# A change to a kernel

A Trainium2 kernel in Tile. Each change is traced through the code before it is run; then its result is given, and at the end why.

## The inputs

From the reference program:

~~~python
kernel_name = 'mk_macaron_d2_jaxref_r8_3ea459'
~~~

The reference program's inputs, by name, type and shape:

~~~text
L0_attn_hidden_states: float32 [4, 512, 256]
L0_attn_Wq: float32 [256, 256]
L0_attn_Wk: float32 [256, 256]
L0_attn_Wv: float32 [256, 256]
L0_attn_Wo: float32 [256, 256]
L0_ffn_wq_gate: int32 [704, 256]
L0_ffn_s_gate: float32 [704]
L0_ffn_wq_up: int32 [704, 256]
L0_ffn_s_up: float32 [704]
L0_ffn_wq_down: int32 [256, 704]
L0_ffn_s_down: float32 [256]
L1_attn_Wq: float32 [256, 256]
L1_attn_Wkv: float32 [256, 128]
L1_attn_Wo: float32 [256, 256]
L1_attn_bo: float32 [256]
L1_ffn_w1: float32 [704, 256]
L1_ffn_w2: float32 [704, 256]
L1_ffn_w3: float32 [256, 704]
~~~

## The kernel

This version passes the check below.

~~~python
from contextlib import ExitStack
import numpy as np
import concourse.bass as bass
import concourse.tile as tile
from concourse import mybir
from concourse.masks import make_identity
from concourse._compat import with_exitstack
F32 = mybir.dt.float32
FR = mybir.dt.float32r
BF = mybir.dt.bfloat16
I32 = mybir.dt.int32
AF = mybir.ActivationFunctionType
ALU = mybir.AluOpType
AX = mybir.AxisListType
PSUM = bass.MemoryType.PSUM
NB = 4
T = 512
NC = 4
D = 256
HID = 704
NMT = 11
EPS_LN = 1e-5
EPS_Q = 1e-8
PLAN = {
    "lnw": 0.1082, "dw": 0.02, "va": -3.2452, "w1": (3.23, 5.1402, 5.278, 5.8437), "la": 10.0549, "lo": 17.0054,
    "F000": (-4.7797, -3.9955, 0.5991, 0.627), "F010": (-2.4824, -1.3829, 0.446, 0.02),
    "F020": (-1.3638, -1.0988, 0.2537, 0.02), "F030": (0.0651, 4.5821, 0.553, 0.052),
    "F001": (5.6832, 7.2392, 0.5108, 0.5201), "F100": (8.4901, 9.5646, 0.227, -0.008),
    "F011": (10.2798, 11.8688, 0.4612, -0.091), "F110": (12.6033, 13.3522, 0.4119, -0.0508),
    "F021": (13.7131, 15.2214, 0.2194, 0.6814), "F120": (16.1663, 17.4558, 0.1237, 0.057),
    "F031": (17.7427, 19.2089, 0.1794, 0.3572), "F130": (20.6648, 21.4405, 0.097, 0.191),
    "F101": (22.2359, 24.7912, 0.25, 0.0563), "F111": (25.133, 28.5272, 0.2253, 0.559),
    "F121": (30.9876, 31.9389, 0.3174, 0.35), "F131": (32.8792, 34.4424, 0.45, -0.035),
    "q": (-5.4943, -4.6753, -4.4887, -3.8, -3.9803, -3.4013),
    "q0": (-2.5968, -2.298, -2.236, -1.8988, -1.881, -2.3597),
    "q1": (-0.825, -0.405, -0.485, 0.081, -0.5019, 0.7836), "fill0": -1.2442, "fill": 0.044,
    "p1": (0.0178, 1.0178), "p10": (-1.1381, -0.5831), "p11": (-0.4778, -0.4629), "p2": (-0.0092, 0.9501),
    "post": (4.1583, 4.2211), "f2": 0.0459,
}
NEG = -1e30
AFTER = mybir.DependencyInfo(mybir.DependencyClass.Sync, mybir.DependencyReason.DATA)
FLOOR = -3e38
NMM, NSC, NOV = 3, 4, 1
NP, NTMP, NRT, NH, NH5 = 6, 4, 4, 5, 1
VS = 17
@with_exitstack
def macaron(ctx, tc, x, gu0, wd0, s0, sd0, wa0, wq1, wkv1, wo1, bo1, gu1, wd1,
            cs, krow, qrow, out):
    nc = tc.nc
    V, S, G, PE, SY = nc.vector, nc.scalar, nc.gpsimd, nc.tensor, nc.sync
    con = ctx.enter_context(tc.tile_pool(name="con", bufs=1))
    wrk = ctx.enter_context(tc.tile_pool(name="wrk", bufs=2))
    drp = ctx.enter_context(tc.tile_pool(name="drp", bufs=2, space=bass.MemoryType.DRAM))
    pmm = ctx.enter_context(tc.tile_pool(name="pmm", bufs=NMM, space=PSUM))
    psc = ctx.enter_context(tc.tile_pool(name="psc", bufs=NSC, space=PSUM))
    pov = ctx.enter_context(tc.tile_pool(name="pov", bufs=NOV, space=PSUM))
    X = [con.tile([128, NC, D], F32, name=f"X{b}") for b in range(NB)]
    def load_x(b):
        for c2 in range(2) if b == 0 else ():
            SY.dma_start(X[b][:, 2 * c2:2 * c2 + 2], x[b, 256 * c2:256 * c2 + 256].rearrange("(c p) d -> p c d", p=128))
        if b:
            SY.dma_start(X[b], x[b].rearrange("(c p) d -> p c d", p=128))
    load_x(0)
    mxt = [con.tile([128, 128], F32, name=f"mxt{i}") for i in range(2)]
    for i in range(2):
        V.memset(mxt[i], 0.0)
    warm = con.tile([128, 1], F32, name="warm")
    G.memset(warm, 0.0)
    S.activation(warm, warm, AF.Silu)
    ident = con.tile([128, 128], F32, name="ident")
    make_identity(nc, ident)
    identb = con.tile([128, 128], BF, name="identb")
    V.tensor_copy(identb, ident)
    mask = con.tile([128, T], BF, name="mask")
    G.memset(mask, 0.0)
    G.affine_select(mask[:, T - 128:T], mask[:, T - 128:T], pattern=[[-1, 128]], compare_op=ALU.is_ge,
                    fill=NEG, base=0, channel_multiplier=1)
    maskT = con.tile([128, 128], BF, name="maskT")
    G.memset(maskT, 0.0)
    G.affine_select(maskT, maskT, pattern=[[1, 128]], compare_op=ALU.is_ge, fill=NEG,
                    base=0, channel_multiplier=-1)
    pw = con.tile([128, NC], F32, name="pw")
    G.memset(pw, -0.5)
    pw_ = pov.tile([128, T], F32, tag="o", name="pwarm")
    for i in range(32):
        PE.matmul(pw_[:, 0:256], mxt[0].bitcast(BF)[:, 0:128], mxt[0].bitcast(BF), start=True, stop=True)
    GU = [con.tile([128, 2, 2, HID], FR, name=f"GU{i}") for i in range(2)]
    WD = [con.tile([128, 6, D], FR, name=f"WD{i}") for i in range(2)]
    s0t = con.tile([128, 12], F32, name="s0t")
    sgh = con.tile([128, 6], F32, name="sgh")
    sgu = con.tile([128, 6], F32, name="sgu")
    su2 = con.tile([128, 6], F32, name="su2")
    sdt = con.tile([128, D], F32, name="sdt")
    H2 = HID // 2
    def shift(i, dst, w):
        if i:
            S.activation(dst, w, AF.Copy, bias=-128.0)
        else:
            V.tensor_scalar(dst, w, -128.0, None, ALU.add)
    def load_ffn0():
        for h in range(2):
            for k in range(2):
                for i in range(2):
                    w = wrk.tile([128, T], I32, tag=("hh", "hl")[i], name=f"gus{k}{i}{h}", bufs=NH)[:, 0:H2]
                    (SY if i else S).dma_start(w, gu0[:, k, i, h * H2:h * H2 + H2])
                    shift(i, GU[0][:, k, i, h * H2:h * H2 + H2], w)
        SY.dma_start(s0t, s0)
        SY.dma_start(sdt, sd0.rearrange("(o d) -> o d", o=1).to_broadcast([128, D]))
        V.tensor_scalar(sgh, s0t[:, 0:6], 0.5, None, ALU.mult)
        V.tensor_scalar(su2, s0t[:, 6:12], 2.0, None, ALU.mult)
        V.tensor_tensor(sgu, s0t[:, 0:6], s0t[:, 6:12], ALU.mult)
        G.tensor_scalar(sdt, sdt, 0.25, None, ALU.mult)
        for k in range(3):
            w = wrk.tile([128, 2, D], I32, tag="P", name=f"wds{k}", bufs=NP)
            SY.dma_start(w, wd0[:, 2 * k:2 * k + 2])
            shift(0, WD[0][:, 2 * k:2 * k + 2], w)
    ab = con.tile([128, 12], F32, name="absum")
    sm = con.tile([128, 4], F32, name="abs3")
    thr = con.tile([128, 6], F32, name="thr")
    def ffn1_pieces():
        for i in range(2):
            for k in range(2):
                for h in range(2):
                    yield i, gu1[:, k, i, h * H2:h * H2 + H2], GU[1][:, k, i, h * H2:h * H2 + H2]
        for j in range(3):
            yield 2, wd1[:, 2 * j:2 * j + 2], WD[1][:, 2 * j:2 * j + 2]
    def piece(src, nm):
        n = int(np.prod(src.shape[1:]))
        w = wrk.tile([128, T], F32, tag="tmp", name=nm, bufs=NTMP)[:, 0:n]
        if len(src.shape) == 3:
            w = w.rearrange("p (k d) -> p k d", d=D)
        SY.dma_start(w, src)
        return w
    def load_ffn1():
        def sums(n, i, src):
            def f():
                if n == 0:
                    G.memset(ab, 0.0)
                w = piece(src, f"ws{n}")
                for k, v in enumerate([w] if n < 10 else [w[:, 0], w[0:64, 1]]):
                    S.activation(v, v, AF.Abs, accum_out=ab[0:v.shape[0], n + k:n + k + 1])
            return f
        def level():
            V.tensor_reduce(sm[:, 0:2], ab[:, 0:8].rearrange("p (i n) -> p i n", i=2), AX.X, ALU.add)
            V.tensor_reduce(sm[:, 2:3], ab[:, 8:12], AX.X, ALU.add)
            pg = pmm.tile([128, 512], F32, tag="mm", name="pgam")
            ones = wrk.tile([128, T], F32, tag="tmp", name="ones", bufs=NTMP)[:, 0:128]
            G.memset(ones, 1.0)
            PE.matmul(pg[:, 0:3], ones, sm[:, 0:3], start=True, stop=True)
            V.tensor_scalar(thr[:, 0:3], pg[:, 0:3], 1.0 / (HID * D), EPS_Q, ALU.mult, ALU.add)
            V.tensor_scalar(thr[:, 3:6], thr[:, 0:3], -0.5, None, ALU.mult)
            V.tensor_scalar(thr[:, 0:3], thr[:, 0:3], 0.5, None, ALU.mult)
        def quant(n, i, src, dst):
            def f():
                w = piece(src, f"wq{n}")
                G.tensor_scalar(dst, w, thr[:, 3 + i:4 + i], None, ALU.is_lt)
                V.scalar_tensor_tensor(dst, w, thr[:, i:i + 1], dst.bitcast(F32), ALU.is_gt, ALU.subtract)
            return f
        ps = list(ffn1_pieces())
        return ([sums(n, i, s) for n, (i, s, d) in enumerate(ps)] + [level] +
                [quant(n, i, s, d) for n, (i, s, d) in enumerate(ps)])
    def split(dst, src):
        S.copy(dst[0], src)
        G.tensor_tensor(dst[1], src, dst[0].bitcast(F32), ALU.subtract)
    cst = con.tile([128, 2, T], F32, name="cst")
    bot = con.tile([128, D], F32, name="bot")
    WA = {}
    ws0 = []
    def fetch_attn0(hs):
        if 0 in hs:
            SY.dma_start(cst, cs)
        for h in hs:
            w = wrk.tile([128, 2, D], F32, tag="P", name=f"wa0s{h}", bufs=NP)
            SY.dma_start(w, wa0[:, h])
            ws0.append(w)
    def load_attn0():
        WA[0] = []
        for h in range(4):
            if h == 3:
                fetch_attn0((3,))
            w = ws0[h]
            d = con.tile([128, 2, 2, D], FR, tag=f"wa{h}", name=f"wa0{h}", bufs=1)
            split([d[:, i] for i in range(2)], w)
            WA[0].append(d)
    def load_attn1(hs):
        if not WA.get(1):
            WA[1] = [None] * 4
            SY.dma_start(bot, bo1.rearrange("(o d) -> o d", o=1).to_broadcast([128, D]))
        for h in hs:
            src, n = ((wq1, D), (wkv1, 128), None, (wo1, D))[h]
            w = piece(src, f"w1s{h}") if n == D else wrk.tile([128, T], F32, tag="tmp", name=f"w1s{h}", bufs=NTMP)
            if n != D:
                w = w[:, 0:2 * n].rearrange("p (k d) -> p k d", d=n)
                SY.dma_start(w, src)
            d = con.tile([128, 2, 2, n], FR, tag=f"wa{h}", name=f"wa1{h}", bufs=1)
            split([d[:, i] for i in range(2)], w)
            WA[1][h] = d
    Qs = [con.tile([128, 4, T], BF, name=f"Qs{i}") for i in range(4)]
    Ks = [con.tile([128, 4, T], BF, name=f"Ks{i}") for i in range(4)]
    VA = [con.tile([128, NC, 16 * VS + 16], F32, name=f"VA{i}") for i in range(2)]
    def va_pads():
        for v in VA:
            G.memset(v, 0.0)
            G.memset(v[:, :, 0:16 * VS].rearrange("p c (h e) -> p c h e", e=VS)[:, :, :, 16:17], 1.0)
    def layernorm(b, tag, xt, nb, first=False, halves=False):
        o = {}
        xn = [None] * NC
        def stats(c0, n):
            mv = wrk.tile([128, NC, 2], F32, tag="mv", name=f"mv{tag}{c0}")[:, 0:n]
            rs = o["rs"] = wrk.tile([128, NC], F32, tag="rs", name=f"rs{tag}{c0}")[:, 0:n]
            for i in range(n):
                bs = wrk.tile([128, 6], F32, tag="bs", name=f"bs{tag}{c0 + i}", bufs=4)
                V.bn_stats(bs, X[b][:, c0 + i])
                V.bn_aggr(mv[:, i], bs)
            (V if first else G).tensor_scalar(rs, mv[:, :, 1], EPS_LN, None, ALU.add)
            mr = o["mr"] = wrk.tile([128, NC], F32, tag="mr", name=f"mr{tag}{c0}")[:, 0:n]
            if not first:
                G.tensor_scalar(mr, mv[:, :, 0], -1.0, None, ALU.mult)
            G.tensor_tensor(rs, rs, pw[:, 0:n], ALU.pow)
            if not first:
                G.tensor_tensor(mr, mr, rs, ALU.mult)
            o["mv"] = mv
        def half(c2):
            def f():
                cs2 = range(2 * c2, 2 * c2 + 2)
                if c2 == 0:
                    o["h"] = wrk.tile([128, 2, T], FR, tag=xt + "h", name=f"xh{tag}", bufs=nb)
                    o["l"] = wrk.tile([128, 2, T], FR, tag=xt + "l", name=f"xl{tag}", bufs=nb)
                if first or halves:
                    stats(2 * c2, 2)
                elif c2 == 0:
                    stats(0, NC)
                mv, rs, mr = o["mv"], o["rs"], o["mr"]
                for c in cs2:
                    i = c % 2 if first or halves else c
                    xn[c] = wrk.tile([128, D], F32, tag="xn", name=f"xn{tag}{c}", bufs=4)
                    if first:
                        V.tensor_scalar(xn[c], X[b][:, c], mv[:, i, 0:1], rs[:, i:i + 1], ALU.subtract, ALU.mult)
                    else:
                        S.activation(xn[c], X[b][:, c], AF.Identity, bias=mr[:, i:i + 1], scale=rs[:, i:i + 1])
                p = pmm.tile([128, 2, D], F32, tag="mm", name=f"lt{tag}{c2}")
                for k in range(2):
                    for c in cs2:
                        PE.transpose(p[:, k, c % 2 * 128:c % 2 * 128 + 128], xn[c][:, k * 128:(k + 1) * 128], ident)
                xh = o["h"][:, :, 256 * c2:256 * c2 + 256]
                S.copy(xh, p)
                V.tensor_tensor(o["l"][:, :, 256 * c2:256 * c2 + 256], p, xh.bitcast(F32), ALU.subtract)
            return f
        return [half(0), half(1)], o
    def ffn(L, b, tag, last=False, big=False, first=False):
        th, xo = layernorm(b, tag, "xf", 1, first)
        ho = {}
        def mtile(m):
            if big:
                p = psc.tile([128, T], F32, tag="s", name=f"p{tag}_{m}")
            else:
                p = pmm.tile([128, T], F32, tag="mm", name=f"p{tag}_{m}")
            n = 0
            for xx in (xo["h"], xo["l"]):
                for k in range(2):
                    w = GU[L][:, k].rearrange("p i h -> p (i h)")
                    PE.matmul(p, w[:, m:m + 128], xx[:, k], start=n == 0, stop=n == 3)
                    n += 1
            return p
        def act(i):
            def f():
                if i < 5:
                    hh = ho["h", i] = wrk.tile([128, T], FR, tag="hh", name=f"hh{tag}{i}", bufs=NH)
                    hl = ho["l", i] = wrk.tile([128, T], FR, tag="hl", name=f"hl{tag}{i}", bufs=NH)
                else:
                    h5 = ho["h", 5] = wrk.tile([128, T], FR, tag="h5", name=f"h5{tag}", bufs=NH5)
                if i < 5:
                    pg = mtile(128 * i)
                    pu = mtile(768 + 128 * i)
                    r = 128
                    g, u = pg, pu
                else:
                    p = mtile(640)
                    r = 64
                    g, u = p[0:64], p[64:128]
                t = wrk.tile([128, T], F32, tag="tmp", name=f"t{tag}_{i}", bufs=NTMP)[0:r]
                h = wrk.tile([128, T], F32, tag="tmp", name=f"h{tag}_{i}", bufs=NTMP)[0:r]
                if L == 0 and big:
                    S.activation(t, g, AF.Silu, scale=s0t[0:r, i:i + 1])
                    V.scalar_tensor_tensor(h, t, su2[0:r, i:i + 1], u, ALU.mult, ALU.mult)
                elif L == 0:
                    S.activation(t, g, AF.Tanh, scale=sgh[0:r, i:i + 1])
                    V.scalar_tensor_tensor(t, t, 1.0, g, ALU.add, ALU.mult)
                    if i < 5:
                        S.activation(h, u, AF.Copy, scale=sgu[:, i:i + 1])
                        G.tensor_tensor(h, t, h, ALU.mult)
                    else:
                        V.scalar_tensor_tensor(h, t, sgu[0:r, i:i + 1], u, ALU.mult, ALU.mult)
                else:
                    S.activation(t, g, AF.Tanh, scale=0.5)
                    V.scalar_tensor_tensor(h, t, 1.0, u, ALU.add, ALU.mult)
                if i < 5:
                    S.copy(hh, h)
                    (V if big and i % 2 or (first or last and big) and i > 2 else G).tensor_tensor(hl, h, hh.bitcast(F32), ALU.subtract)
                else:
                    S.copy(h5[0:64], h)
                    V.tensor_tensor(h5[64:128], h, h5[0:64].bitcast(F32), ALU.subtract)
            return f
        def down(c2):
            def f():
                p = pmm.tile([128, 2, D], F32, tag="mm", name=f"d{tag}_{c2}")
                for cc in range(2):
                    c = 2 * c2 + cc
                    ts = slice(c * 128, (c + 1) * 128)
                    lst = [("h", 5)] + [("h", i) for i in range(5)] + [("l", i) for i in range(5)]
                    for n, (l, i) in enumerate(lst):
                        PE.matmul(p[:, cc], ho[l, i][:, ts], WD[L][:, i], start=n == 0, stop=n == 10)
                xv = X[b][:, 2 * c2:2 * c2 + 2]
                if L == 0:
                    t = wrk.tile([128, 2, D], F32, tag="tmp", name=f"dt{tag}_{c2}", bufs=NTMP)
                    V.tensor_tensor(t, p, sdt.unsqueeze(1).to_broadcast([128, 2, D]), ALU.mult)
                    (V if first else G).tensor_tensor(xv, xv, t, ALU.add)
                else:
                    V.scalar_tensor_tensor(xv, p, 0.25, xv, ALU.mult, ALU.add)
                if last:
                    SY.dma_start(out[b, 256 * c2:256 * c2 + 256].rearrange("(c p) d -> p c d", p=128), xv)
            return f
        return th, [act(i) for i in ((0, 1, 2, 5, 3, 4) if first else (5, 0, 1, 2, 3, 4))], [down(0), down(1)]
    def attn(L, b, tag):
        quick = L == 0 and b == 0
        th, xo = layernorm(b, tag, "xa", 1, halves=quick)
        va = VA[b % 2]
        mr = 96 if L == 0 else 105
        def W(j):
            return [WA[L][j][:, i] for i in range(2)]
        def proj(j, m0, M, nm):
            w = W(j)
            p = pmm.tile([128, T], F32, tag="mm", name=nm)
            n = 0
            for i, xx in ((0, xo["h"]), (1, xo["h"]), (0, xo["l"])):
                for k in range(2):
                    PE.matmul(p[0:M], w[i][:, k, m0:m0 + M], xx[:, k], start=n == 0, stop=n == 5)
                    n += 1
            return p[0:M]
        def tmp(nm):
            return wrk.tile([128, T], F32, tag="rt", name=nm + tag, bufs=NRT)
        def parts(src, dr, nm, own=False, up=False, fast=False):
            M = src.shape[0]
            h, m, l = (2, 1, 0) if up else (0, 1, 2)
            pt = wrk.tile([128, 3, T], BF, tag="tb", name=nm + tag, bufs=2)[128 - M:128]
            r = src if own else tmp(nm + "r")[0:M]
            S.copy(pt[:, h], src)
            V.tensor_tensor(r, src, pt[:, h], ALU.subtract)
            S.copy(pt[:, m], r)
            (V if fast else G).tensor_tensor(pt[:, l], r, pt[:, m], ALU.subtract)
            SY.dma_start(dr.rearrange("i d h t -> (d h) i t"), pt)
        def fill(dst, dr, h0, which):
            ds = dr.rearrange("i d h t -> d i h t")[:, :, h0:h0 + 4]
            for r, q, k in ((0, 0, (1, 3)), (32, (1, 3), 2), (64, (0, 2), (0, 2))):
                i = q if which == "q" else k
                src = ds[:, i[0]:i[1]] if isinstance(i, tuple) else ds[:, i:i + 1].to_broadcast([16, 2, 4, T])
                SY.dma_start(dst[r:r + 32], src)
        def dram(nh, nm):
            return drp.tile([3, 16, nh, T], BF, tag=f"dr{nm}{nh}", name=f"dr{nm}{tag}")
        drs = {}
        def fills(g):
            def f():
                if b == 0:
                    kconst(g)
                fill(Qs[g], drs["q"], 4 * g, "q")
                if L == 0:
                    fill(Ks[g], drs["k"], 4 * g, "k")
                elif g == 0:
                    fill(Ks[b % 2], drs["k"], 0, "k")
            return f
        def rope(j, which):
            def f():
                pa = proj(j, 0, 128, f"pa{which}{tag}")
                pb = proj(j, 128, 128, f"pb{which}{tag}")
                t1, t2, t3, t4 = [tmp(f"r{which}{i}") for i in range(4)]
                cos, sin = cst[:, 0], cst[:, 1]
                V.tensor_tensor(t1, pa, cos, ALU.mult)
                V.tensor_tensor(t4, pa, sin, ALU.mult)
                V.tensor_tensor(t2, pb, sin, ALU.mult)
                V.tensor_tensor(t3, pb, cos, ALU.mult)
                G.tensor_tensor(t1, t1, t2, ALU.subtract)
                (V if quick else G).tensor_tensor(t3, t3, t4, ALU.add)
                dr = dram(16, which)
                parts(t1, dr[:, 0:8], f"ra{which}", True, which == "k")
                parts(t3, dr[:, 8:16], f"rc{which}", True, which == "k", quick)
                drs[which] = dr
            return f
        def q1():
            dr = dram(16, "q")
            for j in range(2):
                parts(proj(0, j * 128, 128, f"pq{j}{tag}"), dr[:, 8 * j:8 * j + 8], f"q{j}")
            drs["q"] = dr
        def k1():
            dr = dram(4, "k")
            kv = tmp("kv")
            S.copy(kv, proj(1, 0, 128, f"pk{tag}"))
            parts(kv[64:128], dr, "k", True, True)
            drs["k"] = dr
            p = pmm.tile([128, NC, 64], F32, tag="mm", name=f"pv{tag}")
            for c in range(NC):
                PE.transpose(p[:, c], kv[0:64, c * 128:(c + 1) * 128], ident[0:64, 0:64])
            dv = va[:, :, 0:4 * VS].rearrange("p c (h e) -> p c h e", e=VS)
            S.copy(dv[:, :, :, 0:16], p.rearrange("p c (h e) -> p c h e", e=16))
        def kconst(i):
            if L == 0:
                SY.dma_start(Ks[i][96:98], krow[6:8].unsqueeze(1).to_broadcast([2, 4, T]))
            else:
                if i < 2:
                    SY.dma_start(Ks[i][96:107], krow.unsqueeze(1).to_broadcast([11, 4, T]))
                SY.dma_start(Qs[i][96:105], qrow[:, 4 * i:4 * i + 4])
        def vproj(c2):
            def f():
                p = pmm.tile([128, 2, D], F32, tag="mm", name=f"pv{c2}{tag}")
                for cc in range(2):
                    ts = slice((2 * c2 + cc) * 128, (2 * c2 + cc + 1) * 128)
                    n = 0
                    for i, xx in ((0, xo["h"]), (1, xo["h"]), (0, xo["l"])):
                        for k in range(2):
                            PE.matmul(p[:, cc], xx[:, k, ts], W(2)[i][:, k], start=n == 0, stop=n == 5)
                            n += 1
                dv = va[:, 2 * c2:2 * c2 + 2, 0:16 * VS].rearrange("p c (h e) -> p c h e", e=VS)
                S.copy(dv[:, :, :, 0:16], p.rearrange("p c (h e) -> p c h e", e=16))
            return f
        def kst(g):
            return Ks[g] if L == 0 else Ks[b % 2]
        def pass1(g):
            Q, K = Qs[g], kst(g)
            def unit(c, hs, N):
                def f():
                    mx = mxt[g % 2][:, 0:16].rearrange("p (h c) -> p h c", h=4)
                    p = psc.tile([128, T], F32, tag="s", name=f"s1_{g}{c}{hs[0]}{tag}")
                    st = N
                    for i, h in enumerate(hs):
                        PE.matmul(p[:, i * st:i * st + N], Q[0:mr, h, c * 128:(c + 1) * 128],
                                  K[0:mr, h, 0:N], start=True, stop=True)
                    for i, h in enumerate(hs):
                        pi = p[:, i * st:i * st + N]
                        V.tensor_tensor_reduce(pi, pi, mask[:, T - N:T], 1.0, FLOOR, ALU.add, ALU.max,
                                               mx[:, h, c:c + 1])
                return f
            def fin():
                pt = pmm.tile([128, T], F32, tag="mm", name=f"mt{g}{tag}")
                PE.transpose(pt[:, 0:128], mxt[g % 2], ident)
                mt = wrk.tile([16, 2, 128], BF, tag="mt", name=f"mts{g}{tag}")
                V.tensor_scalar(mt[:, 0], pt[0:16, 0:128], -1.0, None, ALU.mult)
                V.scalar_tensor_tensor(mt[:, 1], pt[0:16, 0:128], -1.0, mt[:, 0], ALU.mult, ALU.subtract)
                for l in range(2):
                    SY.dma_start(Q[mr + l:mr + l + 1], mt[:, l])
            us = [unit(0, (0, 1, 2, 3), 128), unit(1, (0, 1), 256), unit(1, (2, 3), 256)]
            us += [unit(c, (h,), 128 * (c + 1)) for c in (2, 3) for h in range(4)]
            return us, fin
        co = {}
        def pass2(g):
            Q, K = Qs[g], kst(g)
            nr = mr + 2
            o = [None]
            def steep(h):
                return L == 1 and g == 0 and h == 0
            pt = {}
            def expo(kc, hs):
                def f():
                    N = T - 128 * kc
                    n = len(hs)
                    P = wrk.tile([128, T], F32, tag="P", name=f"P{g}{kc}{hs[0]}{tag}", bufs=NP)
                    P = P[:, 0:n * N].rearrange("p (h n) -> p h n", h=n)
                    p = psc.tile([128, T], F32, tag="s", name=f"s2_{g}{kc}{hs[0]}{tag}")
                    for i, h in enumerate(hs):
                        PE.matmul(p[:, i * N:i * N + N], K[0:nr, h, kc * 128:(kc + 1) * 128],
                                  Q[0:nr, h, kc * 128:T], start=True, stop=not steep(h))
                        if steep(h):
                            PE.matmul(p[:, i * N:i * N + 128], identb, maskT, start=False, stop=True)
                        pt[kc, h] = P[:, i]
                    pt["last"] = S.activation(P, p[:, 0:n * N].rearrange("p (a n) -> p a n", n=N), AF.Exp, scale=0.25)
                    if not steep(hs[-1]):
                        pt["last"] = G.affine_select(P[:, :, 0:128], P[:, :, 0:128], pattern=[[0, n], [1, 128]],
                                                     compare_op=ALU.is_ge, fill=0.0, base=0, channel_multiplier=-1)
                return f
            def pv(kc):
                def f():
                    if kc == 0:
                        o[0] = pov.tile([128, T], F32, tag="o", name=f"o{g}{tag}")
                    with tc.high_priority(20):
                        for h in range(4):
                            hv = 4 * g + h if L == 0 else h
                            m = PE.matmul(o[0][32 * h:32 * h + 32, kc * 128:T], va[:, kc, hv * VS:hv * VS + 32],
                                          pt[kc, h], start=kc == 0, stop=kc == 3)
                            if kc < 3 and h < 3:
                                tc.add_manual_dep(m.ins if hasattr(m, "ins") else m, (pt["last"].ins if hasattr(pt["last"], "ins") else pt["last"]).name, AFTER, reason="side by side")
                return f
            us = []
            for kc in range(NC):
                n = (1, 1, 2, 4)[kc]
                us += [expo(kc, tuple(range(h, h + n))) for h in range(0, 4, n)] + ([pv(kc)] if kc < 2 else [])
            us += [pv(2), pv(3)]
            ot = [None]
            def evac():
                ot[0] = wrk.tile([128, T], F32, tag="oT", name=f"oT{g}{tag}", bufs=1)
                S.copy(ot[0], o[0])
            def fin():
                if g == 0:
                    co["c"] = wrk.tile([128, NC, D], F32, tag="ctx", name=f"ctx{tag}", bufs=1)
                ctxt, oT = co["c"], ot[0]
                pt = pmm.tile([128, NC, 4, 32], F32, tag="mm", name=f"ot{g}{tag}")
                for c in range(NC):
                    PE.transpose(pt[:, c].rearrange("p i e -> p (i e)"), oT[:, c * 128:(c + 1) * 128], ident)
                ri = wrk.tile([128, NC, 4, 1], F32, tag="ri", name=f"ri{g}{tag}")
                V.reciprocal(ri, pt[:, :, :, 16:17])
                V.tensor_tensor(ctxt[:, :, 64 * g:64 * g + 64].rearrange("p c (i e) -> p c i e", e=16),
                                pt[:, :, :, 0:16], ri.to_broadcast([128, NC, 4, 16]), ALU.mult)
            return us + [evac], fin
        def ctr(k):
            def f():
                if k == 0:
                    co["h"] = wrk.tile([128, 2, T], FR, tag="ch", name=f"ch{tag}", bufs=1)
                    co["l"] = wrk.tile([128, 2, T], FR, tag="cl", name=f"cl{tag}", bufs=1)
                ctxt, ch, cl = co["c"], co["h"], co["l"]
                p = pmm.tile([128, T], F32, tag="mm", name=f"ct{k}{tag}")
                for c in range(NC):
                    PE.transpose(p[:, c * 128:(c + 1) * 128], ctxt[:, c, k * 128:(k + 1) * 128], ident)
                S.copy(ch[:, k], p)
                V.tensor_tensor(cl[:, k], p, ch[:, k].bitcast(F32), ALU.subtract)
            return f
        def oproj(c2):
            def f():
                p = pmm.tile([128, 2, D], F32, tag="mm", name=f"po{c2}{tag}")
                for cc in range(2):
                    ts = slice((2 * c2 + cc) * 128, (2 * c2 + cc + 1) * 128)
                    n = 0
                    for i, xx in ((0, co["h"]), (1, co["h"]), (0, co["l"])):
                        for k in range(2):
                            PE.matmul(p[:, cc], xx[:, k, ts], W(3)[i][:, k], start=n == 0, stop=n == 5)
                            n += 1
                xv = X[b][:, 2 * c2:2 * c2 + 2]
                if L == 1:
                    G.tensor_tensor(xv, xv, bot.unsqueeze(1).to_broadcast([128, 2, D]), ALU.add)
                V.tensor_tensor(xv, xv, p, ALU.add)
            return f
        pre = [list(th), [rope(1, "k"), vproj(0), vproj(1)] if L == 0 else [k1]]
        pre[0] += [rope(0, "q")] if L == 0 else [q1]
        if quick:
            pre = [list(th) + [rope(1, "k")], [rope(0, "q"), vproj(0), vproj(1)]]
        return dict(pre=pre, fills=fills, pass1=pass1, pass2=pass2,
                    post=[ctr(0), ctr(1), oproj(0), oproj(1)])
    load_ffn0()
    load_x(1)
    fetch_attn0((0, 1, 2))
    for b in range(2, NB):
        load_x(b)
    plan = []
    def put(t0, t1, fs):
        for i, f in enumerate(fs):
            plan.append((t0 + (t1 - t0) * i / len(fs), f))
    def ff(L, b, s, big=0):
        key = f"F{L}{b}{s}"
        t0, t1, dl, dd = PLAN[key]
        ln, act, down = ffn(L, b, f"f{L}{s}{b}", last=(L == 1 and s == 1), big=bool(big), first=key == "F000")
        put(t0 - dl, t0 - dl + PLAN["lnw"], ln)
        put(t0, t1, act)
        put(t1 + dd, t1 + dd + PLAN["dw"], down)
    for b in range(NB):
        for L in range(2):
            for s in range(2):
                ff(L, b, s, big=(L, b, s) in ((0, 0, 0), (0, 1, 0), (1, 3, 1)))
    put(PLAN["va"], PLAN["va"], [va_pads, load_attn0])
    at = [attn(n // 4, n % 4, f"a{n // 4}{n % 4}") for n in range(8)]
    w1 = load_ffn1()
    put(PLAN["w1"][0], PLAN["w1"][1], w1[:12])
    put(PLAN["w1"][2], PLAN["w1"][3], w1[12:])
    put(PLAN["la"], PLAN["la"], [lambda: load_attn1((0, 1))])
    put(PLAN["lo"], PLAN["lo"], [lambda: load_attn1((3,))])
    for n in range(8):
        a = at[n]
        q = PLAN[f"q{n}"] if f"q{n}" in PLAN else [4 * n + v for v in PLAN["q"]]
        put(q[0], q[1], a["pre"][0][:2])
        put(q[2], q[3], a["pre"][0][2:])
        put(q[4], q[5], a["pre"][1])
        for g in range(4):
            s = 4 * n + g
            f0 = PLAN["fill0"] + .01 * g if n == 0 else s - 3 + PLAN["fill"]
            put(f0, f0, [a["fills"](g)])
            u, fin = a["pass1"](g)
            o = PLAN[f"p1{s}"] if s < 2 else [s - 2 + v for v in PLAN["p1"]]
            put(o[0], o[1], u + [fin])
            u, fin = a["pass2"](g)
            put(s + PLAN["p2"][0], s + PLAN["p2"][1], u)
            put(s + PLAN["p2"][1] + PLAN["f2"], 0, [fin])
        put(4 * n + PLAN["post"][0], 4 * n + PLAN["post"][1], a["post"])
    plan.sort(key=lambda e: e[0])
    for _, f in plan:
        f()
def _chunks(w, k):
    return np.ascontiguousarray(w.reshape(k, 128, w.shape[1]).transpose(1, 0, 2))
def _gate_up(wg, wu):
    return np.stack([_chunks(wg.T, 2), np.roll(_chunks(wu.T, 2), 64, axis=2)], axis=2)
def _down(wd):
    w = wd.T
    return _chunks(np.concatenate([w, w[640:704]], axis=0), 6)
def _parts(v):
    out = []
    v = v.astype(np.float32).astype(np.float64)
    for _ in range(3):
        m, e = np.frexp(v)
        out.append(np.ldexp(np.rint(m * 256.0) / 256.0, e).astype(np.float32))
        v = v - out[-1]
    return out
def kernel(**inputs):
    import concourse.bacc as _bacc
    from ml_dtypes import bfloat16 as BF16
    from concourse.bass_utils import run_bass_kernel_spmd as _run
    I = {k: np.asarray(v) for k, v in inputs.items()}
    wg, wu, wd = I["L0_ffn_wq_gate"], I["L0_ffn_wq_up"], I["L0_ffn_wq_down"]
    s0 = np.zeros((128, 12), np.float32)
    for i, s in enumerate((I["L0_ffn_s_gate"], I["L0_ffn_s_up"])):
        for m in range(6):
            v = s[128 * m:128 * m + 128]
            s0[:len(v), 6 * i + m] = v
    perm = np.array([h * 16 + e for e in range(16) for h in range(16)])
    kperm = np.array([g * 16 + e for e in range(16) for g in range(4)])
    wa0 = np.stack([
        _chunks(I["L0_attn_Wq"].T[:, perm], 2),
        _chunks(I["L0_attn_Wk"].T[:, perm], 2),
        _chunks(I["L0_attn_Wv"].T, 2),
        _chunks(I["L0_attn_Wo"].T, 2)], axis=1)
    wkv = I["L1_attn_Wkv"]
    wq1, wo1 = _chunks(I["L1_attn_Wq"][:, perm], 2), _chunks(I["L1_attn_Wo"], 2)
    wkv1 = _chunks(np.concatenate([wkv[:, 64:], wkv[:, kperm]], axis=1), 2)
    half = np.arange(0, 16, 2, dtype=np.float32) / np.float32(16)
    inv = (np.float32(1.0) / np.power(np.float32(10000.0), half)).astype(np.float32)
    fr = np.arange(T, dtype=np.float32)[None, :] * inv[:, None]
    cs = np.stack([np.repeat(np.cos(fr), 16, axis=0), np.repeat(np.sin(fr), 16, axis=0)], axis=1).astype(np.float32)
    start = 2.0 ** (-2.0 ** (-(np.log2(16) - 3.0)))
    slopes = np.array([start ** (i + 1) for i in range(16)], np.float32)
    pos = np.arange(T, dtype=np.float32)
    one = np.ones(T, np.float32)
    hi, lo = (pos >= 256).astype(np.float32), pos % 256
    krow = np.stack([hi, hi, hi, lo, lo, lo, one, one, one, one, one])
    s4 = 4.0 * slopes[:, None].astype(np.float64) * np.ones((1, T))
    qrow = np.stack(_parts(256.0 * s4) + _parts(s4) + _parts(-s4 * pos))
    ins = {
        "x": I["L0_attn_hidden_states"],
        "gu0": _gate_up(wg, wu), "wd0": _down(wd), "s0": s0, "sd0": I["L0_ffn_s_down"],
        "wa0": wa0, "wq1": wq1, "wkv1": wkv1, "wo1": wo1, "bo1": I["L1_attn_bo"],
        "gu1": _gate_up(I["L1_ffn_w1"], I["L1_ffn_w2"]), "wd1": _down(I["L1_ffn_w3"]),
        "cs": cs, "krow": krow.astype(BF16), "qrow": qrow.astype(BF16),
    }
    nc = _bacc.Bacc("TRN2", target_bir_lowering=False, num_devices=1)
    arrays, args = {}, []
    for name, a in ins.items():
        a = np.ascontiguousarray(a)
        arrays[f"in_{name}_dram"] = a
        args.append(nc.dram_tensor(f"in_{name}_dram", a.shape, mybir.dt.from_np(a.dtype),
                                   kind="ExternalInput").ap())
    args.append(nc.dram_tensor("out_0_dram", (NB, T, D), F32, kind="ExternalOutput").ap())
    with tile.TileContext(nc, schedule_with_timeline_sim=True) as tc:
        macaron(tc, *args)
    r = _run(nc, [arrays], core_ids=[0])
    return r.results[0]["out_0_dram"]
~~~

## The check

Each version is built for the chip and then run in the instruction-level simulator with its race detector on. The run must end, and the outputs must be finite and agree with the reference within bounds. A version can fail by a data race, a semaphore race, a deadlock, NaN or inf, wrong values, a read of memory that it has not written, or a refusal by the build. The simulator fills memory that was never written with NaN and refuses most reads of bytes that still belong to an earlier tile. Tile gives a tile its slot at its first write; tiles of one tag take their slots in the order in which the code first writes them, while other ready work may be reordered; a deadlock over slots is found when the kernel is built.

## Change 1, to the kernel above

~~~diff
--- before.py
+++ after.py
@@ -321,6 +321,12 @@
                     SY.dma_start(out[b, 256 * c2:256 * c2 + 256].rearrange("(c p) d -> p c d", p=128), xv)
             return f
         return th, [act(i) for i in ((0, 1, 2, 5, 3, 4) if first else (5, 0, 1, 2, 3, 4))], [down(0), down(1)]
+    used = [0]
+    def spare():
+        used[0] += 1
+        room = [k.rearrange("p h t -> p (h t)").bitcast(F32)[:, T * i:T * i + T] for k in Ks[2:] for i in range(2)]
+        room += [cst[:, i] for i in range(2)]
+        return room[used[0] // 2 % 6] if used[0] % 2 else None
     def attn(L, b, tag):
         quick = L == 0 and b == 0
         th, xo = layernorm(b, tag, "xa", 1, halves=quick)
@@ -461,7 +467,9 @@
                 def f():
                     N = T - 128 * kc
                     n = len(hs)
-                    P = wrk.tile([128, T], F32, tag="P", name=f"P{g}{kc}{hs[0]}{tag}", bufs=NP)
+                    P = spare() if L == 1 else None
+                    if P is None:
+                        P = wrk.tile([128, T], F32, tag="P", name=f"P{g}{kc}{hs[0]}{tag}", bufs=NP)
                     P = P[:, 0:n * N].rearrange("p (h n) -> p h n", h=n)
                     p = psc.tile([128, T], F32, tag="s", name=f"s2_{g}{kc}{hs[0]}{tag}")
                     for i, h in enumerate(hs):
@@ -490,7 +498,7 @@
             us = []
             for kc in range(NC):
                 n = (1, 1, 2, 4)[kc]
-                us += [expo(kc, tuple(range(h, h + n))) for h in range(0, 4, n)] + ([pv(kc)] if kc < 2 else [])
+                us += [expo(kc, tuple(range(h, h + n))) for h in range(0, 4, n)] + ([pv(0), pv(1)] if kc == 1 else [])
             us += [pv(2), pv(3)]
             ot = [None]
             def evac():
~~~

### Trace

1. The diff, in order.
   - Hunk 1 adds counter `used` and `spare()`. On odd counts it returns one of six [128,512] F32 views: two halves each of `Ks[2]` and `Ks[3]`, and `cst[:, 0]` and `cst[:, 1]`. On even counts it returns None.
   - Hunk 2, in `expo`: at `L == 1`, P comes from `spare()` when it gives a view, otherwise from tag "P" (bufs=NP=6). At L 0, always from tag "P".
   - Hunk 3, for both layers: `pv(0)` moves from after the kc=0 expos to after the kc=1 expos, directly before `pv(1)`.

2. Shape of the views. `Ks[i]` is [128,4,512] BF, 4096 bytes per partition, which is 1024 F32. The slices `T*i : T*i+T` for i=0,1 cover 0:512 and 512:1024. `cst[:, i]` is 512 F32. The largest `n*N` in `expo` is 512 (kc=0: 1x512; kc=1: 384; kc=2: 2x256; kc=3: 4x128). All fit. Exp on ScalarE and `affine_select` on GpSimd write SBUF, and the matmul reads F32 SBUF as before. No bound is crossed.

3. Do other users still need those bytes? `kst` returns `Ks[b % 2]` at L 1, and `fills` and `kconst` at L 1 write K only at indices 0 and 1. The last L 0 reader of `Ks[3]` is pass2 of s=15, planned from 14.9908 to 15.9501. The first L 1 expo is at 15.9908. `cst` is read only in `rope`, whose last call is planned near 4*3-3.4, about 8.6. The program order is right, and Tile derives WAR and WAW edges from tile accesses, here on `con` tiles. This closes.

4. Reuse of rooms at L 1. A group makes 4+4+2+1=11 expo calls, so the parity changes from group to group. With `used[0] // 2 % 6`, calls 1,3,5,7,9,11 take rooms 0..5, and call 13 takes room 0 again. Call 13 is the second expo of the next group; the earlier group's `pv(0)` has been traced by then, so its read precedes the rewrite. Before a group's `pv(0)`, the eight kc=0 and kc=1 expos take four pool slots and four rooms. Four fit in six. The rooms are sound in this count.

5. The same count at L 0, where the ternary gives None and every P is a pool tile. Order for s=0: `expo(0,(0,))` .. `expo(0,(3,))` are P0..P3, `expo(1,(0,))` .. `expo(1,(3,))` are P4..P7, then `pv(0)`, `pv(1)`. With NP=6, P0..P5 fill the slots. P6 needs a released slot, and P7 another. P0..P3 are read only by `pv(0)`, P4..P7 only by `pv(1)`.

6. Does that alone stop the schedule? Other ready work may be reordered, so `pv(0)` on PE, reading only P0..P3 and `va`, could be scheduled while Exp of P6 lacks a slot. On data edges alone it would free four slots. The manual edges have to be tested.

7. `pv` has `if kc < 3 and h < 3: tc.add_manual_dep(m..., pt["last"]..., AFTER, reason="side by side")`. The name AFTER and the skipped h=3 (which at kc=0 formerly read the last tile anyway) show the matmul waiting for `last`. `pt["last"]` is looked up when `pv` is traced. Formerly, at `pv(0)`, it was the `affine_select` on P3. Now eight expos have run, so it is the select on P7.

8. Following the edges: `pv(0)` matmuls h=0,1,2 wait for the select on P7. That select follows Exp on P7, the first write, which needs a slot. P0, P1, P2 are released only after those three matmuls. `pv(0)` h=3 has no manual edge, so it may run early and release P3; P6 takes that slot. P7 then needs another. P4 and P5 are released by `pv(1)` h=0 and h=1, which carry the same edge to P7's select. P6 is held for `pv(1)` h=2, again with the edge. Seven slots' worth is the most obtainable, and eight are needed. The cycle is P7 slot → pv matmul → P7 select → P7 slot.

9. Can older tiles help? The earlier users of tag "P" (`wds`, `wa0s`) only hold slots; the count above already supposes all six are free. Later groups are ordered behind P7 in the tag. Priority from `high_priority(20)` breaks no edge. `pv(2)` formerly used `last` from kc=3: with P0..P3 and P4..P7 already consumable, just three further tiles were live, so the old order fitted.

10. Forecast: the room views are the conspicuous part, and they hold. The moved `pv(0)` re-aims its manual edges at the eighth P tile while layer 0 still owns six slots. On every schedule the first layer-0 group cannot place P7, and the build should find the slot cycle.

Verdict before the run: it deadlocks (chance of passing: 4 in 100).

### Result

The version deadlocked.

~~~text
DeadlockException: Deadlock detected!
Tile P012a00_1352 (needed by I-1355, InstActivation from kernel.py::481) is waiting for a slot of tag 'P' of pool 'wrk' (bufs=6); all of that tag's slots are held by P000a00_1287, P001a00_1301, P002a00_1324, P003a00_1329, P010a00_1339, P011a00_1347.
Tile s1_231a00_1409 (needed by I-1410, InstMatmult from kernel.py::440) is waiting for a slot of tag 's' of pool 'psc' (bufs=4); all of that tag's slots are held by s2_012a00_1353, s2_013a00_1375, s2_020a00_1395, s2_022a00_1404.
If the tiles on a line above must be live at the same time, raise bufs= for their tag or give some of them another tag.
  line 662, in kernel: with tile.TileContext(nc, schedule_with_timeline_sim=True) as tc:
~~~

## Trying a fix

Steps 5 to 8 found this cycle. P012a00, the seventh tile, waits; P000 to P003, P010 and P011 hold all six slots, so even `pv(0)`'s h=3 released nothing. Layer 0 needs its old order; two more 2 KiB slots would overrun the roughly 208 KiB partition.

~~~diff
--- before.py
+++ after.py
@@ -499,5 +499,5 @@
             for kc in range(NC):
                 n = (1, 1, 2, 4)[kc]
-                us += [expo(kc, tuple(range(h, h + n))) for h in range(0, 4, n)] + ([pv(0), pv(1)] if kc == 1 else [])
+                us += [expo(kc, tuple(range(h, h + n))) for h in range(0, 4, n)] + ([pv(kc)] if kc < 2 and L == 0 else [pv(0), pv(1)] if kc == 1 else [])
             us += [pv(2), pv(3)]
             ot = [None]
~~~

Layer 0 regains the order that passed with six slots. Layer 1 keeps the late `pv(0)`: its eight early tiles use four slots and four rooms, whatever the parity, so P7's select is reachable before any release. The psc line should vanish as a consequence. The remaining risk is the views over `Ks[2]`, `Ks[3]` and `cst`, which this run did not reach in the simulator; their last layer-0 readers are traced earlier, and the slices do not overlap. Chance of passing: 88 in 100.

The patched version passed the check.

The run confirms that layer 0 schedules and that the layer 1 views and late `pv(0)` pass together; the patched version was not run on a chip. The patch cures the fault for the check and gives up the late `pv(0)` at layer 0. "Layer 0 needs its old order" is too strong: by count, `pv(0)` after the second kc=1 expo also fits six slots, which no run tested.

## Why change 1 failed

A manual edge whose target is looked up at trace time under a key that every producer overwrites, such as `pt["last"]`, binds a consumer to the newest tile. Every tile of the tag first written up to that one must therefore find a slot without a release that waits on the consumer. The rule comes from the `add_manual_dep` line and `bufs=NP`. Before the change `pv(0)` stood after four expos, so its edge pointed at the select on the fourth tile, inside six slots. After it, eight expos come first, so at layer 0 the edge points at the select on the eighth tile, which cannot have a slot until `pv(0)` releases some.

The message shows that h=3, which has no manual edge, freed nothing either; likely it keeps its place behind the three earlier matmuls into the same `o[0]` bank. The psc line is likely a follow-on of Exps without a P slot.

On a chip. The build stops while the instructions are being ordered, so no program exists and nothing reaches a chip.

The trace in hindsight. The forecast of the trace was right. Steps 7 and 8 decided it: `pt["last"]`, read at trace time, becomes the select on the eighth tile. Step 8 is false in "it may run early and release P3; P6 takes that slot" and in "Seven slots' worth is the most obtainable": six is the most. Step 10's "cannot place P7" holds, but the first tile refused is already P6. Step 3 is false in "about 8.6": the last `rope` is first of three in its window, at 12-3.9803 = 8.0197. The cause stands without the early release. The room views pass in the patched version, which keeps `spare()`.

To carry over. When a consumer is moved later past producers of a slot-limited tag, count the tiles first written before it that no other consumer releases in time, and re-evaluate any manual dependency whose target is looked up at trace time, such as `pt["last"]`. An edge that moves to a tile beyond `bufs` in that count closes a cycle if the readers that would free the slots wait on it.
